# Graph attention over edges sorted by destination, with normalised node outputs

A Trainium2 kernel in raw Bass, and a series of changes to it. Each change is traced through the code, then its result is given.

The kernel projects node features into key, value and query tables, each split into three bf16 parts, and counts edges to give each one a place in an order grouped by source tile. For each `it` it picks table rows with one-hot matmuls, copies them into `payload` on the scalar engine and scatters them from gpsimd into `rows_dram`, whose tail blocks the sync engine has first filled from `pad_rows`. For each `j` it loads `BPI` sorted blocks, forms clipped scores, takes `Exp`, and adds the weighted sums into `acc`, with the work on block `k` staggered over steps by `lagged`. Five instruction streams run side by side, ordered against each other by counting semaphores, and single or double buffers such as `rows_bank`, `dst_rows` and `masked` are released by such counts. A final stage divides by the weights, normalises and stores.

## The inputs

The reference program's inputs, by name, type and shape:

~~~text
x: float32 [6250, 96]
src: int32 [200000]
dst: int32 [200000]
L0_gnn_qW: float32 [96, 96]
L0_gnn_kW: float32 [96, 96]
L0_gnn_vW: float32 [96, 96]
~~~

## The kernel

This version passes the check below. Parts that the changes do not touch are left out, as marked.

~~~python
from contextlib import ExitStack
import concourse.bass as bass
from concourse import mybir
ALU = mybir.AluOpType
ACT = mybir.ActivationFunctionType
AX = mybir.AxisListType
F32 = mybir.dt.float32
BF16 = mybir.dt.bfloat16
I32 = mybir.dt.int32
U32 = mybir.dt.uint32
P = 128
HEADS = 4
CLIP = 10.0
EPS_W = 1e-8
EPS_LN = 1e-5
ROWS_IT = 16
GROUP = 8
UNIT = 4
PARTS = (32, 34, 32)
BPI = 6
TURN = 7
TSLOT = 4
BLK = 4
WROW = 196
TAG = 192
# ... lines 26 to 41 left out
def segments(rows, alone, begins):
    runs = []
    for row in rows:
        last = runs[-1][-1] if runs else None
        if (last and not (alone(row) or alone(last) or begins(row))
                and all((a is None) == (b is None) and (a is None or b == a + 1) for a, b in zip(last, row))):
            runs[-1].append(row)
        else:
            runs.append([row])
    return [(r[0], len(r)) for r in runs]
def gnn_program(nc, x, src, dst, wq, wk, wv, out):
    N, D = x.shape
    E = src.shape[0]
    DH = D // HEADS
    NPART = len(PARTS)
    NT = -(-N // P)
    NB = NT + 1
    FULL_NT = N // P
    NREST = N - FULL_NT * P
    NTAB = (NT + 1) * P
    EIT = ROWS_IT * P
    ITERS = sum(PARTS)
    IT0 = [sum(PARTS[:p]) for p in range(NPART)]
    EFULL = E // EIT
    EREST = E - EFULL * EIT
    BROWS = BLK * P
    GITERS = [-(-(n * EIT // BROWS + NT) // BPI) for n in PARTS]
    J0 = [sum(GITERS[:p]) for p in range(NPART)]
    JS = sum(GITERS)
    NBLK = JS * BPI
    SORTED = NBLK * BROWS
    GROUPS = ROWS_IT // GROUP
    BATCHES = 2 * GROUPS
    UNITS = ROWS_IT // UNIT
    PAIRS = ROWS_IT // 2
    KVS = 3
    STEPS = max(BPI, UNITS + 1, BATCHES + 1)
    FAR = 1 << 20
    AW = D + HEADS
# ... lines 81 to 83 left out
    CHUNKS = [(NT * c // 4, NT * (c + 1) // 4) for c in range(4)]
    TI = FULL_NT // TSLOT
    before, rows = timetable(PARTS, GITERS, TI)
    kv3 = nc.dram_tensor("kv3_table", (NTAB, 3 * 2 * D), BF16).ap()
    rows_dram = nc.dram_tensor("sorted_rows", (SORTED, WROW), F32).ap()
    base_tmp = nc.dram_tensor("base_tmp", (ITERS, GROUPS), I32).ap()
    over_tmp = nc.dram_tensor("over_tmp", (ITERS, 1), F32).ap()
    with ExitStack() as ctx:
        def sb(name, shape, dt):
            return ctx.enter_context(nc.sbuf_tensor(name, shape, dt))
        def sem(name):
            return ctx.enter_context(nc.semaphore(name))
        def sems(name, n):
            return [sem(f"{name}{i}") for i in range(n)]
# ... lines 98 to 146 left out
        WORK = 15800
# ... lines 148 to 185 left out
        def ps(name, shape):
            return ctx.enter_context(nc.psum_tensor(name, shape, F32))
# ... lines 188 to 261 left out
        sum_made = sems("sum_made", BPI)
        acc_made = sems("acc_made", BPI)
        square_made = sem("square_made")
        centered = sem("centered")
        y_made = sem("y_made")
        stored = sem("stored")
        NCONST = 20
        def lagged(s, lag, j, j1, drain=False):
            if s >= lag:
                return None if drain or s - lag >= BPI else (s - lag, j1)
            return None if isinstance(j, int) and j == 0 else (s - lag + BPI, j)
        def one_free(eng, sem_list, k, j, j1):
            if k:
                eng.wait_ge(sem_list[k - 1], j1)
            elif not (isinstance(j, int) and j == 0):
                eng.wait_ge(sem_list[-1], j)
        def slot_free(eng, sem_list, n, slots, it, it1):
            if n >= slots:
                eng.wait_ge(sem_list[n - slots], it1)
            elif not (isinstance(it, int) and it == 0):
                eng.wait_ge(sem_list[max(m for m in range(len(sem_list)) if m % slots == n)], it)
        def plus(eng, v, by):
            return v + by if isinstance(v, int) else eng.snap(v + by)
        def times(eng, v, by, more=0):
            return v * by + more if isinstance(v, int) else eng.snap(v * by + more)
        def loop(eng, n, emit):
            emit(0)
            with eng.Fori(0, n - 1) as i:
                emit(eng.snap(i + 1))
        COUNTED = ITERS * GROUPS
        def alone(row):
            return 0 in row
        def begins(row):
            return row[0] in IT0 or row[1] in J0 or (row[2] is not None and 2 * row[2] in IT0)
        def run(eng, rows, emit, enter=None, begins=begins):
            for first, n in segments(rows, alone, begins):
                if enter:
                    enter(*first)
                if n == 1:
                    emit(*first)
                else:
                    with eng.Fori(0, n) as i:
                        emit(*(None if v is None else eng.snap(i + v) for v in first))
        def words(eng, regs, table, at, top):
            eng.reg_load(regs, table[0:1, bass.ds(at, len(regs))])
            return [eng.snap(x, min_val=0, max_val=top) for x in regs]
        block = ctx.enter_context(nc.Block())
        @block.gpsimd
        def _(pool):
            pool.memset(ident_f[:], 0.0).then_inc(consts, 1)
            pool.memset(ident_b[:], 0.0).then_inc(consts, 1)
            pool.memset(below_b[:], 1.0).then_inc(consts, 1)
            pool.wait_ge(consts, 3)
            for m in (ident_f, ident_b):
                pool.affine_select(out=m[:], in_=m[:], compare_op=ALU.not_equal, fill=1.0, base=0,
                                   pattern=[[-1, P]], channel_multiplier=1).then_inc(consts, 1)
            pool.affine_select(out=below_b[:], in_=below_b[:], compare_op=ALU.is_gt, fill=0.0, base=0,
                               pattern=[[1, P]], channel_multiplier=-1).then_inc(consts, 1)
            pool.memset(last3[:], 0.0).then_inc(consts, 1)
            pool.memset(q3[:, FULL_NT:NT + 1], 0.0).then_inc(consts, 1)
            for held, pattern, by in ((node_col, [[P, 2]], 1), (node_row, [[1, P], [0, BLK]], 0),
                                      (tile_row, [[1, NB], [0, GROUP]], 0)):
                pool.iota(held[:], pattern, base=0, channel_multiplier=by,
                          allow_small_or_imprecise_dtypes=True).then_inc(consts, 1)
            pool.memset(pad_rows[:], 0.0).then_inc(consts, 1)
            pool.wait_ge(consts, 12)
            pool.memset(pad_rows[:, :, TAG:TAG + 1], -1.0).then_inc(consts, 1)
            pool.memset(ones_b[:], 1.0).then_inc(consts, 1)
            pool.memset(zeros_b[:], 0.0).then_inc(consts, 1)
            pool.memset(one_row[:], 1.0).then_inc(consts, 1)
            pool.memset(acc[:], 0.0).then_inc(consts, 1)
            pool.memset(payload[:, :, TAG:WROW], 0.0).then_inc(consts, 1)
            pool.memset(x_all[:, FULL_NT, :], 0.0).then_inc(consts, 1)
            pool.memset(base[:, :, NT:NB], float(FAR)).then_inc(consts, 1)
            pool.wait_ge(kept_edges, 2 * ROWS_IT)
            pool.iota(blk_iota[0:1, :], [[1, NBLK]], base=0, channel_multiplier=0,
                      allow_small_or_imprecise_dtypes=True).then_inc(consts, 1)
            pool.wait_ge(flag_made, 1)
            over = pool.value_load(flag_i[0:1, 0:1], min_val=0, max_val=1)
            pool.wait_ge(table_out, 16 * FULL_NT)
            pool.wait_ge(rest_out, 32)
            last_place = pool.to_reg(SORTED - 1)
            last_row = pool.to_reg(NTAB - 1)
            def scatter(u, it1):
                pool.wait_ge(payload_made[2 * u + 1], it1)
                pool.sem_inc(pool_turn, 1)
                for k in range(UNIT * u, UNIT * (u + 1)):
                    pool.indirect_dma_start(
                        out=rows_dram, out_offset=bass.IndirectOffsetOnAxis(ap=place_now[:, k:k + 1], axis=0),
                        in_=payload[:, k, :], in_offset=None,
                        bounds_check=last_place, oob_is_err=False).then_inc(scattered[u], 16)
            def fast(it):
                it1 = pool.snap(it + 1)
                it2 = pool.snap(it * 2 + 2)
                for u in range(UNITS):
                    if u % 2 == 0:
                        pool.wait_ge(tags_made[u // 2], it2)
                    scatter(u, it1)
            COUNTS = 3
            def slow(it):
                it1 = pool.snap(it + 1)
                it2 = pool.snap(it * 2 + 2)
                for g in range(GROUPS):
# ... lines 365 to 367 left out
                    for u in range(2 * g, 2 * g + 2):
                        pool.wait_ge(payload_made[2 * u + 1], it1)
                    pool.wait_ge(tags_made[g], it2)
                    pool.tensor_copy(dst_now[:], dst_col[:, bass.ds(it, 1), g * GROUP:(g + 1) * GROUP]
# ... lines 372 to 383 left out
                    pool.wait_ge(slow_step, added)
                    pool.tensor_tensor(to, to, far_rows[:, :, 2, :], ALU.add).then_inc(slow_step, 1)
                    pool.wait_ge(slow_step, summed)
                    for u in range(2 * g, 2 * g + 2):
                        scatter(u, it1)
            def spread(one):
                for p in range(NPART):
                    pool.wait_ge(tails_out[p], 16 * NT)
                    with pool.Fori(IT0[p], IT0[p] + PARTS[p]) as it:
                        one(it)
# ... lines 394 to 398 left out
        def _(sp):
            sp.wait_ge(edge_pads, 2)
            for flat, held in ((src, edge_i), (dst, dest_i)):
                sp.dma_start(held[0:EFULL, :], flat[0:EFULL * EIT].rearrange("(i e) -> i e", e=EIT)
                             ).then_inc(edges_in, 16)
                sp.dma_start(held[EFULL:EFULL + 1, 0:EREST],
                             flat[EFULL * EIT:E].rearrange("(i e) -> i e", i=1)).then_inc(edges_in, 16)
            for n, w in enumerate((wk, wv, wq)):
                sp.dma_start(weights[:, n * D:(n + 1) * D], w).then_inc(loads, 16)
            tail_regs = [sp.alloc_register(f"tail{k}") for k in range(TURN)]
            lo_regs = [sp.alloc_register(f"window{g}") for g in range(GROUPS)]
            start_regs = [sp.alloc_register(f"start{k}") for k in range(BPI)]
            rows_of_block = rows_dram.rearrange("(b p k) w -> b p k w", p=P, k=BLK)
            def of_block(b):
                return rows_of_block[bass.ds(b, 1)].rearrange("b p k w -> (b p) k w")
            def table_rows(at, parts, done):
                sp.dma_start(kv3[at, :].rearrange("p (a b) -> p a b", a=3), parts[:, :, 0:2 * D]
                             ).then_inc(done, 16)
            def outs(j):
                for s in range(TSLOT):
                    sp.wait_ge(low_made, times(sp, j, TSLOT, s + 1))
                    table_rows(bass.ds(j * (TSLOT * P) + s * P, P), parts3[:, s], table_out)
            def features(j):
                for s in range(TSLOT):
                    if not isinstance(j, int):
                        sp.wait_ge(xT_made, j)
                    sp.dma_start(x_in[:, s, :], x[bass.ds(j * (TSLOT * P) + s * P, P), :]
                                 ).then_inc(x_loaded, 16)
                if not isinstance(j, int):
                    outs(sp.snap(j - 1))
            def pad_tails(at, regs, p):
                for b in words(sp, regs, tail_i, at, NBLK - 1):
                    sp.dma_start(of_block(b), pad_rows[:]).then_inc(tails_out[p], 16)
            def features_and_tails(j):
                features(j)
                if isinstance(j, int):
                    sp.wait_ge(consts, NCONST)
                    sp.wait_ge(tables_made, 1)
                pad_tails(times(sp, j, TSLOT), tail_regs[0:TSLOT], 0)
            loop(sp, TI, features_and_tails)
            pad_tails(FULL_NT, tail_regs[0:1], 0)
            sp.wait_ge(xT_made, TI)
            sp.dma_start(x_in[0:NREST, 0, :], x[FULL_NT * P:N, :]).then_inc(x_loaded, 16)
            outs(TI - 1)
            sp.wait_ge(low_made, FULL_NT + 1)
            table_rows(slice(FULL_NT * P, NT * P), last3, rest_out)
            sp.wait_ge(consts, NCONST)
            sp.dma_start(kv3[NT * P:NTAB, :], zeros_b[:]).then_inc(rest_out, 16)
            sp.dma_start(x_all[:, 0:FULL_NT, :], x[0:FULL_NT * P, :].rearrange("(t p) d -> p t d", p=P)
                         ).then_inc(loads, 16)
            sp.dma_start(x_all[0:NREST, FULL_NT, :], x[FULL_NT * P:N, :]).then_inc(loads, 16)
            def with_tails(row):
                it, j, *_ = row
                if it is None:
                    return it, j, None
                p = max(q for q in range(NPART) if IT0[q] <= it)
                n = it - IT0[p]
                return it, j, (p + 1) * TURN + n if p + 1 < NPART and n < TURN else None
            sp.wait_ge(table_out, 16 * FULL_NT)
            sp.wait_ge(rest_out, 32)
            sp.wait_ge(base_in, 32)
            part = [0]
            def enter(it, j, n):
                if n is not None:
                    part[0] = n // TURN
                if j in J0:
                    p = J0.index(j)
                    for u in range(UNITS):
                        sp.wait_ge(scattered[u], 16 * UNIT * (IT0[p] + PARTS[p]))
            def emit(it, j, n):
                def window_of(g, lo):
                    if not (isinstance(it, int) and it == 0):
                        sp.wait_ge(kv_made[4 * g + 3], it)
                    sp.dma_start(window[:, g].rearrange("p a b -> p (a b)"), kv3[bass.ds(lo, P), :]
                                 ).then_inc(window_in[g], 16)
                def load(k, b):
                    if not (isinstance(j, int) and j == 0):
                        sp.wait_ge(msg_made[k], j)
                    sp.dma_start(blk[:, k], of_block(b)).then_inc(blk_in[k], 16)
                if it is not None:
                    los = words(sp, lo_regs, base_i, it * GROUPS, N - 1)
                    window_of(0, los[0])
                if j is not None:
                    starts = words(sp, start_regs, start_i, j * BPI, NBLK - 1)
                    for k in range(2):
                        load(k, starts[k])
                if it is not None:
                    window_of(1, los[1])
                if j is not None:
                    for k in range(2, BPI):
                        load(k, starts[k])
                if n is not None:
                    pad_tails(times(sp, n, TURN), tail_regs, part[0])
            sp_rows = [with_tails(row) for row in rows]
            run(sp, sp_rows, emit, enter,
                begins=lambda row: row[0] in IT0 or row[1] in J0 or (row[2] is not None and row[2] % TURN == 0))
            for c, (lo, hi) in enumerate(CHUNKS):
                sp.wait_ge(y_made, c + 1)
                full = min(hi, FULL_NT)
                sp.dma_start(out[lo * P:full * P, :].rearrange("(t p) d -> p t d", p=P),
                             acc[:, lo:full, 0:D]).then_inc(stored, 16)
                if hi == NT:
                    sp.dma_start(out[FULL_NT * P:N, :], acc[0:NREST, FULL_NT, 0:D]).then_inc(stored, 16)
            sp.wait_ge(stored, 16 * (len(CHUNKS) + 1))
        @block.scalar
        def _(act):
# ... lines 505 to 509 left out
            act.dma_start(overs_f[:], over_tmp.rearrange("(o a) b -> o (a b)", o=1)).then_inc(base_in, 16)
            act.wait_ge(consts, NCONST)
            def high(s, j, n, parts):
                act.wait_ge(proj_made, times(act, j, TSLOT, s + 1))
                act.activation(parts[0:n, 0, :], proj_ps[s][0:n, :], ACT.Copy).then_inc(high_made, 1)
            def keep_q(s, j, n, parts, to):
                act.wait_ge(low_made, times(act, j, TSLOT, s + 1))
                act.activation(to, parts[0:n, :, 2 * D:3 * D], ACT.Copy).then_inc(q_kept, 1)
            def enter(it, j, r, t):
                if it == 0:
                    act.wait_ge(xT_made, TI + 1)
                    act.activation(xT[0:D, 0, 0:NREST], xT_ps[:, 0, 0:NREST], ACT.Copy).then_inc(xT_kept, 1)
                    high(0, TI, NREST, last3)
                    keep_q(0, TI, NREST, last3, q3[0:NREST, FULL_NT])
                if it in IT0:
                    p = IT0.index(it)
                    act.wait_ge(place_made, 2 * (IT0[p] + PARTS[p]))
            def emit(it, j, r, t, drain=False):
                if it is not None:
                    it1, it64 = plus(act, it, 1), times(act, it, 16 * UNIT)
                    here = bass.ds(it, 1)
                if j is not None:
                    j1, j16 = plus(act, j, 1), times(act, j, 16, 16)
                for s in range(STEPS):
                    if t is not None:
                        if s == 1:
                            act.wait_ge(xT_made, plus(act, t, 1))
                            act.activation(xT[0:D], xT_ps, ACT.Copy).then_inc(xT_kept, 1)
                        if s == 2:
                            if not isinstance(t, int):
                                act.wait_ge(table_out, times(act, t, 16 * TSLOT))
                            for q in range(TSLOT):
                                high(q, t, P, parts3[:, q])
                        if s == 4:
                            for q in range(TSLOT):
                                keep_q(q, t, P, parts3[:, q],
                                       q3[:, bass.ds(times(act, t, TSLOT, q), 1), :, :].rearrange("p o a d -> p (o a) d"))
                    if it is not None and s < UNITS:
                        act.wait_ge(spread_rows[s], it1)
                        slot_free(act, pick_made, s, 2, it, it1)
                        act.activation(dst_rows[:, s % 2], rows_bank[:], ACT.Copy).then_inc(rows_kept[s], 1)
                    if j is not None:
                        if at := lagged(s, 3, j, j1, drain):
                            k, n = at
                            act.wait_ge(clip_made[k], n)
                            act.activation(msg[:, k, :, D:AW], clipped[:, k], ACT.Exp).then_inc(exp_made[k], 1)
                        if at := lagged(s, 0, j, j1, drain):
                            k, n = at
                            act.wait_ge(blk_in[k], j16)
                            act.activation(tags[:, k, :].unsqueeze(2), blk[:, k, :, TAG:TAG + 1], ACT.Copy
                                           ).then_inc(tag_made[k], 1)
                    if it is not None and s in (0, 2):
                        g = s // 2
                        cols = slice(g * GROUP, (g + 1) * GROUP)
                        if not (isinstance(it, int) and it == 0):
                            act.wait_ge(scattered[2 * g], it64)
                            act.wait_ge(scattered[2 * g + 1], it64)
                        act.activation(place_now[:, cols], place[:, here, cols].rearrange("p a b -> p (a b)"),
                                       ACT.Copy).then_inc(tags_made[g], 1)
                        act.activation(payload[:, cols, TAG:TAG + 1].rearrange("p a b -> p (a b)"),
                                       src_node[:, here, cols].rearrange("p a b -> p (a b)"), ACT.Copy
                                       ).then_inc(tags_made[g], 1)
                    if j is not None:
                        if at := lagged(s, 1, j, j1, drain):
                            k, n = at
                            act.wait_ge(turned_made[k], n)
                            act.activation(hot_T[:, k], turned, ACT.Copy).then_inc(hotT_made[k], 1)
                            act.wait_ge(hot_made[k], n)
                            act.activation(hot_f[:, k], hot[:, k].rearrange("p n b -> p b n"), ACT.Copy)
                    if it is not None and 1 <= s <= UNITS:
                        for n in (2 * s - 2, 2 * s - 1):
                            act.wait_ge(kv_made[n], it1)
                            act.activation(payload[:, 2 * n:2 * n + 2, 0:2 * D],
                                           kv_bank[n % KVS][:, 0:4 * D].rearrange("p (b d) -> p b d", b=2),
                                           ACT.Copy).then_inc(payload_made[n], 1)
            run(act, before + rows, emit, enter)
            emit(None, JS, None, None, drain=True)
            for c, (lo, hi) in enumerate(CHUNKS):
                act.wait_ge(centered, c + 1)
                act.activation(sq_all[:, lo:hi, :], acc[:, lo:hi, 0:D], ACT.Square).then_inc(square_made, 1)
            act.wait_ge(centered, len(CHUNKS) + 1)
            act.activation(stat[:, 3, :], stat[:, 2, :], ACT.Sqrt).then_inc(square_made, 1)
        @block.tensor
        def _(pe):
            pe.wait_ge(consts, NCONST)
            pe.wait_ge(edges_f, 2)
            for n in range(2 * ROWS_IT):
# ... lines 597 to 619 left out
            mm.then_inc(tilerow_made, 1)
            pe.wait_ge(tables_made, 1)
            pe.wait_ge(loads, 48)
            def turn(s, n, last):
                mm = pe.transpose(xT_ps[:, s, 0:n], x_in[0:n, s, :], ident_f[0:n, 0:n])
                if last:
                    mm.then_inc(xT_made, 1)
            def project(s, j, n):
                if not (isinstance(j, int) and j == 0):
                    pe.wait_ge(split_step, times(pe, j, 2 * TSLOT, s + 1 - 2 * TSLOT))
                pe.matmul(proj_ps[s][0:n, :], xT[0:D, s, 0:n], weights[:], start=True, stop=True
                          ).then_inc(proj_made, 1)
            pe.wait_ge(local_made, GROUPS)
            tile_regs = [pe.alloc_register(f"tile{k}") for k in range(BPI)]
            part = [0]
            def enter(it, j, r, t):
                if r is not None and 2 * r in IT0:
                    part[0] = IT0.index(2 * r)
                if it == 0:
                    pe.wait_ge(xT_kept, TI)
                    pe.wait_ge(x_loaded, 16 * (FULL_NT + 1))
                    turn(0, NREST, True)
                    pe.wait_ge(xT_kept, TI + 1)
                    project(0, TI, NREST)
                    pe.wait_ge(split_step, 2 * FULL_NT + 2)
                    pe.wait_ge(q_kept, FULL_NT + 1)
                if j == 0:
                    pe.wait_ge(masked_made, ITERS * GROUPS)
                    pe.wait_ge(carry_made, ITERS * GROUPS + NPART)
            def emit(it, j, r, t, drain=False):
                if it is not None:
                    it1, it16 = plus(pe, it, 1), times(pe, it, 16, 16)
                    sel = ident_b[0:ITERS, bass.ds(it, 1)].to_broadcast([ITERS, P])
                if j is not None:
                    j1 = plus(pe, j, 1)
                    LQ = 2
# ... lines 656 to 661 left out
                def total(h):
                    pe.wait_ge(hits_made, times(pe, r, BATCHES, COUNTED + h + 1))
                    pe.wait_ge(carry_made, times(pe, r, BATCHES, h + part[0] + 1))
                    for c in range(GROUP):
                        mm = pe.matmul(totals, ones_b[:], hits[:, h, :, c:c + 1].rearrange("p t c -> p (t c)"),
                                       start=(c == 0), stop=(c == GROUP - 1))
                    mm.then_inc(totals_made, 1)
                def rank(h):
                    now = hits[:, h]
                    to = ranks[h % 2].rearrange("p (t c) -> p t c", c=GROUP)
                    if h >= 2 or not isinstance(r, int) or r:
                        pe.wait_ge(masked_made, times(pe, r, BATCHES, h - 1))
                    pe.matmul(to, below_b[:], now, start=True, stop=False)
                    for c in range(GROUP - 1):
                        pe.matmul(to[:, :, c + 1:], ones_b[:],
                                  now[:, :, c:c + 1].to_broadcast([P, NB, GROUP - 1 - c]),
                                  start=False, stop=False)
                    pe.matmul(to, ident_f[:], carry[:, h].unsqueeze(2).to_broadcast([P, NB, GROUP]),
                              start=False, stop=True).then_inc(ranks_made, 1)
                for s in range(STEPS):
                    if t is not None and s == 0:
                        if not isinstance(t, int):
                            pe.wait_ge(xT_kept, t)
                        pe.wait_ge(x_loaded, times(pe, t, 16 * TSLOT, 16 * TSLOT))
                        for q in range(TSLOT):
                            turn(q, P, q == TSLOT - 1)
# ... lines 688 to 691 left out
                    if it is not None and s < UNITS:
                        u = s
                        slot_free(pe, rows_kept, u, 1, it, it1)
                        pe.matmul(rows_bank[:], sel,
                                  dst_local[0:ITERS, UNIT * u:UNIT * (u + 1), :].rearrange("p a b -> p (a b)"),
                                  start=True, stop=True).then_inc(spread_rows[u], 1)
                    if j is not None:
                        if at := lagged(s, 2, j, j1, drain):
# ... lines 700 to 702 left out
                            for b in range(BLK):
                                for a in range(3):
                                    mm = pe.matmul(picked_q[:, b, :], hot_T[:, k, b, :],
                                                   q3[:, bass.ds(tiles[s], 1), a, :].rearrange("p a d -> p (a d)"),
                                                   start=(a == 0), stop=(a == 2))
                            mm.then_inc(q_made[k], 1)
                        if at := lagged(s, 1, j, j1, drain):
                            k, n = at
# ... lines 711 to 715 left out
                    if it is not None and 1 <= s <= UNITS:
                        u = s - 1
                        pe.wait_ge(pick_made[u], it1)
                        if u % 2 == 0:
                            pe.wait_ge(window_in[u // 2], it16)
# ... lines 721 to 744 left out
        def _(dve):
            step = [0]
            def link(ins):
                step[0] += 1
                ins.then_inc(dve_step, 1)
                dve.wait_ge(dve_step, step[0])
# ... lines 751 to 779 left out
            dve.tensor_scalar(flag_i[:], flag_f[:], float(P - 1), None, ALU.is_gt).then_inc(flag_made, 1)
            dve.wait_ge(consts, NCONST)
            def hit(q, row, h):
                dve.tensor_tensor(hits[:, q], src_tile[:, bass.ds(row, 1), h * GROUP:(h + 1) * GROUP]
                                  .to_broadcast([P, NB, GROUP]), tile_row[:], ALU.is_equal).then_inc(hits_made, 1)
            for p in range(NPART):
                first = IT0[p] // 2
                def pair(i, fresh=False):
                    for q in range(4):
                        if not fresh:
                            dve.wait_ge(count_used, dve.snap(i * 4 + (4 * first + q + 1 - 4)))
                        hit(q, i * 2 + (IT0[p] + q // 2), q % 2)
# ... lines 792 to 799 left out
                dve.tensor_reduce(count[:, p, :], hist[:, 0:NT * GROUP].rearrange("p (t c) -> p t c", c=GROUP),
                                  AX.X, ALU.add).then_inc(count_made, 1)
            dve.wait_ge(count_made, NPART)
            link(dve.tensor_copy(count_i[:], count[:]))
# ... lines 804 to 823 left out
            for p in range(NPART):
                link(dve.tensor_copy(tile_f[0:1, J0[p] * BPI:(J0[p] + GITERS[p]) * BPI],
                                     tile_ps[p][:, 0:GITERS[p] * BPI]))
            dve.wait_ge(consts, NCONST + 1)
            link(dve.tensor_copy(tile_i[:], tile_f[0:1]))
            link(dve.tensor_scalar(live_f[0:1], tile_f[0:1], float(NT), None, ALU.is_lt))
# ... lines 830 to 832 left out
            def first_rest(s, made, n, parts):
                dve.wait_ge(proj_made, made)
                dve.wait_ge(high_made, made)
                dve.tensor_tensor(rest[0:n, s, :], proj_ps[s][0:n, :], parts[0:n, 0, :], ALU.subtract
                                  ).then_inc(split_step, 1)
            def second(s, done, n, parts):
                dve.wait_ge(split_step, done)
                dve.tensor_copy(parts[0:n, 1, :], rest[0:n, s, :]).then_inc(split_step, 1)
            def third(s, done, n, parts):
                dve.wait_ge(split_step, done)
                dve.tensor_tensor(parts[0:n, 2, :], rest[0:n, s, :], parts[0:n, 1, :], ALU.subtract
                                  ).then_inc(low_made, 1)
            acc_regs = [dve.alloc_register(f"tile{k}") for k in range(BPI)]
            part = [0]
            def enter(it, j, r, t):
                if it == 0:
                    first_rest(0, FULL_NT + 1, NREST, last3)
                    second(0, 2 * FULL_NT + 1, NREST, last3)
                    third(0, 2 * FULL_NT + 2, NREST, last3)
                if r is not None and 2 * r in IT0:
                    part[0] = IT0.index(2 * r)
                    if part[0]:
                        dve.wait_ge(carry_made, BATCHES * r + part[0])
                    dve.tensor_copy(carry[:, 0], base[:, part[0], :]).then_inc(carry_made, 1)
            def emit(it, j, r, t, drain=False):
                LA = 4
# ... lines 859 to 868 left out
                def batch(h):
                    return times(dve, r, 2, h // GROUPS)
                def add_totals(h):
                    dve.wait_ge(totals_made, times(dve, r, BATCHES, h + 1))
                    dve.wait_ge(carry_made, times(dve, r, BATCHES, h + part[0] + 1))
                    dve.tensor_tensor(carry[:, (h + 1) % BATCHES], carry[:, h], totals, ALU.add
                                      ).then_inc(carry_made, 1)
                def mask(h):
                    dve.wait_ge(ranks_made, times(dve, r, BATCHES, h + 1))
                    if h >= 2 or not isinstance(r, int) or r:
                        dve.wait_ge(place_made, times(dve, r, BATCHES, h - 1))
                    dve.tensor_tensor(masked[:, h % 2].rearrange("p t c -> p (t c)"), ranks[h % 2],
                                      hits[:, h].rearrange("p t c -> p (t c)"), ALU.mult).then_inc(masked_made, 1)
                def places(h):
                    g = h % GROUPS
                    dve.wait_ge(masked_made, times(dve, r, BATCHES, h + 1))
                    dve.tensor_reduce(place[:, bass.ds(batch(h), 1), g * GROUP:(g + 1) * GROUP]
                                      .rearrange("p a c -> p (a c)"),
                                      masked[:, h % 2].rearrange("p t c -> p c t"), AX.X, ALU.add
                                      ).then_inc(place_made, 1)
                for s in range(STEPS):
                    if r is not None:
# ... lines 891 to 909 left out
                    if it is not None and s < UNITS:
                        u = s
                        dve.wait_ge(rows_kept[u], it1)
                        slot_free(dve, kv_made[1::2], u, 2, it, it1)
                        dve.tensor_scalar(pick[:, u % 2], dst_rows[:, u % 2], node_col[:, 0:1], None, ALU.is_equal
                                          ).then_inc(pick_made[u], 1)
                    if j is not None:
                        if at := lagged(s, 3, j, j1, drain):
                            k, n = at
                            dve.wait_ge(exp_made[k], n)
                            dve.tensor_tensor(
                                msg[:, k, :, 0:D].rearrange("p b (h f) -> p b h f", h=HEADS),
                                blk[:, k, :, D:2 * D].rearrange("p b (h f) -> p b h f", h=HEADS),
                                msg[:, k, :, D:AW].unsqueeze(3).to_broadcast([P, BLK, HEADS, DH]),
                                ALU.mult).then_inc(msg_made[k], 1)
                        if at := lagged(s, 2, j, j1, drain):
                            k, n = at
                            dve.wait_ge(q_made[k], n)
                            dve.tensor_tensor(qk[:, k], picked_q, blk[:, k, :, 0:D], ALU.mult
                                              ).then_inc(qk_made[k], 1)
                        if at := lagged(s, LA, j, j1, drain):
                            k, n = at
                            dve.wait_ge(sum_made[k], n)
                            one_free(dve, acc_made, k, j, n)
                            now = acc[:, bass.ds(tiles[s], 1), :].rearrange("p a d -> p (a d)")
                            dve.tensor_tensor(now, now, sums, ALU.add).then_inc(acc_made[k], 1)
                    if r is not None:
                        if 2 <= s <= BATCHES + 1:
                            mask(s - 2)
                        if 3 <= s <= BATCHES + 2:
                            places(s - 3)
                    if j is not None and (at := lagged(s, 2, j, j1, drain)):
                        k, n = at
                        dve.wait_ge(qk_made[k], n)
                        dve.tensor_reduce(score[:, k], qk[:, k].rearrange("p b (h f) -> p (b h) f", h=HEADS),
                                          AX.X, ALU.add).then_inc(score_made, 1)
                        dve.wait_ge(score_made, times(dve, j, BPI, k + 1 if s >= 2 else k + 1 - BPI))
                        dve.tensor_scalar(clipped[:, k].rearrange("p b h -> p (b h)"), score[:, k], -CLIP, CLIP,
                                          ALU.max, ALU.min).then_inc(clip_made[k], 1)
                if r is not None:
                    for h in range(STEPS - 3, BATCHES):
                        places(h)
            run(dve, before + rows, emit, enter)
            emit(None, JS, None, None, drain=True)
            dve.wait_ge(acc_made[BPI - 1], JS)
            link(dve.tensor_scalar(inv, acc[:, 0:NT, D:AW], EPS_W, None, ALU.add))
            link(dve.reciprocal(inv, inv))
# ... lines 957 to 978 left out
_INS = ["x", "src", "dst", "L0_gnn_qW", "L0_gnn_kW", "L0_gnn_vW"]
def kernel(**inputs):
# ... lines 981 to 985 left out
    for name in _INS:
        a = np.ascontiguousarray(inputs[name])
        arrays[f"in_{name}"] = a
        args.append(nc.dram_tensor(f"in_{name}", a.shape, mybir.dt.from_np(a.dtype), kind="ExternalInput").ap())
    x, src, dst, wq, wk, wv = args
    out = nc.dram_tensor("out", arrays["in_x"].shape, F32, kind="ExternalOutput").ap()
# ... lines 992 to 995 left out
~~~

## The check

Each version is built for the chip and then run in the instruction-level simulator with its race detector on. The run must end, and the outputs must be finite and agree with the reference within bounds. A version can fail by a data race (a PSUM bank conflict among them), a semaphore race, a deadlock, NaN or inf, wrong values, a read of memory that it has not written, or a refusal by the build. The simulator fills memory that was never written with NaN and refuses most reads of bytes that still belong to an earlier tile.

## Change 1, to the kernel above

~~~diff
--- before.py
+++ after.py
@@ -405,12 +405,6 @@
                              flat[EFULL * EIT:E].rearrange("(i e) -> i e", i=1)).then_inc(edges_in, 16)
             for n, w in enumerate((wk, wv, wq)):
                 sp.dma_start(weights[:, n * D:(n + 1) * D], w).then_inc(loads, 16)
-            tail_regs = [sp.alloc_register(f"tail{k}") for k in range(TURN)]
-            lo_regs = [sp.alloc_register(f"window{g}") for g in range(GROUPS)]
-            start_regs = [sp.alloc_register(f"start{k}") for k in range(BPI)]
-            rows_of_block = rows_dram.rearrange("(b p k) w -> b p k w", p=P, k=BLK)
-            def of_block(b):
-                return rows_of_block[bass.ds(b, 1)].rearrange("b p k w -> (b p) k w")
             def table_rows(at, parts, done):
                 sp.dma_start(kv3[at, :].rearrange("p (a b) -> p a b", a=3), parts[:, :, 0:2 * D]
                              ).then_inc(done, 16)
@@ -426,17 +420,7 @@
                                  ).then_inc(x_loaded, 16)
                 if not isinstance(j, int):
                     outs(sp.snap(j - 1))
-            def pad_tails(at, regs, p):
-                for b in words(sp, regs, tail_i, at, NBLK - 1):
-                    sp.dma_start(of_block(b), pad_rows[:]).then_inc(tails_out[p], 16)
-            def features_and_tails(j):
-                features(j)
-                if isinstance(j, int):
-                    sp.wait_ge(consts, NCONST)
-                    sp.wait_ge(tables_made, 1)
-                pad_tails(times(sp, j, TSLOT), tail_regs[0:TSLOT], 0)
-            loop(sp, TI, features_and_tails)
-            pad_tails(FULL_NT, tail_regs[0:1], 0)
+            loop(sp, TI, features)
             sp.wait_ge(xT_made, TI)
             sp.dma_start(x_in[0:NREST, 0, :], x[FULL_NT * P:N, :]).then_inc(x_loaded, 16)
             outs(TI - 1)
@@ -447,6 +431,15 @@
             sp.dma_start(x_all[:, 0:FULL_NT, :], x[0:FULL_NT * P, :].rearrange("(t p) d -> p t d", p=P)
                          ).then_inc(loads, 16)
             sp.dma_start(x_all[0:NREST, FULL_NT, :], x[FULL_NT * P:N, :]).then_inc(loads, 16)
+            tail_regs = [sp.alloc_register(f"tail{k}") for k in range(TURN)]
+            lo_regs = [sp.alloc_register(f"window{g}") for g in range(GROUPS)]
+            start_regs = [sp.alloc_register(f"start{k}") for k in range(BPI)]
+            rows_of_block = rows_dram.rearrange("(b p k) w -> b p k w", p=P, k=BLK)
+            def of_block(b):
+                return rows_of_block[bass.ds(b, 1)].rearrange("b p k w -> (b p) k w")
+            def pad_tails(n, p):
+                for b in words(sp, tail_regs, tail_i, n * TURN, NBLK - 1):
+                    sp.dma_start(of_block(b), pad_rows[:]).then_inc(tails_out[p], 16)
             def with_tails(row):
                 it, j, *_ = row
                 if it is None:
@@ -454,6 +447,9 @@
                 p = max(q for q in range(NPART) if IT0[q] <= it)
                 n = it - IT0[p]
                 return it, j, (p + 1) * TURN + n if p + 1 < NPART and n < TURN else None
+            sp.wait_ge(tables_made, 1)
+            with sp.Fori(0, TURN) as i:
+                pad_tails(i, 0)
             sp.wait_ge(table_out, 16 * FULL_NT)
             sp.wait_ge(rest_out, 32)
             sp.wait_ge(base_in, 32)
@@ -488,7 +484,7 @@
                     for k in range(2, BPI):
                         load(k, starts[k])
                 if n is not None:
-                    pad_tails(times(sp, n, TURN), tail_regs, part[0])
+                    pad_tails(n, part[0])
             sp_rows = [with_tails(row) for row in rows]
             run(sp, sp_rows, emit, enter,
                 begins=lambda row: row[0] in IT0 or row[1] in J0 or (row[2] is not None and row[2] % TURN == 0))
@@ -875,8 +871,6 @@
                                       ).then_inc(carry_made, 1)
                 def mask(h):
                     dve.wait_ge(ranks_made, times(dve, r, BATCHES, h + 1))
-                    if h >= 2 or not isinstance(r, int) or r:
-                        dve.wait_ge(place_made, times(dve, r, BATCHES, h - 1))
                     dve.tensor_tensor(masked[:, h % 2].rearrange("p t c -> p (t c)"), ranks[h % 2],
                                       hits[:, h].rearrange("p t c -> p (t c)"), ALU.mult).then_inc(masked_made, 1)
                 def places(h):
~~~

The change moves the first part's tail padding out of the feature loop into a later loop of `TURN` passes, and drops the wait on `place_made` from `mask`. Two things are to be checked: whether `tails_out[0]` reaches the `16 * NT` that `spread` waits for, and whether each half of `masked` has been read by `places` before `mask` writes it again.

`with sp.Fori(0, TURN) as i:` calls `pad_tails(i, 0)` seven times, and each call loads `len(tail_regs)` = 7 words at `n * TURN`. That is words 0 to 48, or 49 stores of 16. Parts 1 and 2 are padded the same way, by seven rows with `n < TURN` of seven stores each, against the same `16 * NT`, so NT is 49 and `tails_out[0]` reaches 784. The waits on `consts` and `tables_made` stand ahead of the loop. This place holds.

`masked` has two halves, chosen by `h % 2`. The vector engine runs `mask(s - 2)` and then `places(s - 3)`: step 2 writes half 0, step 3 reads it in `places(0)`, and step 4 writes half 0 again in `mask(2)`. At r = 0 the wait left in `mask(2)` is `ranks_made` at 3. `rank(2)` itself waits for `masked_made` at 1, which is the end of `mask(0)` and not of `places(0)`.

No remaining wait of `mask` carries `place_made`. The Trainium skill's VectorE page states that the DRAIN between operations is no data-visibility fence, so queue position does not order the pair. The write of `masked` in `mask(2)` races with the read in `places(0)`.

Verdict: it fails with a data race.

Result: the version failed with a data race.

~~~text
RaceCondition: Single-core race (core 0)
WRITE(masked) without proper synchronization with prior op READ(masked) which is DVE instruction #301, but this WRITE is only synchronized with DVE instructions through #299.
Prior Instruction I-5305 : DVE TensorReduce wait:S[masked_made]>=1 out=[dt.float32@bits_i_set:[[1568, 128], [1, 8]]] in=[dt.float32@masked_set:[[800, 128], [1, 8], [8, 50]]] op=AluOpType.add axis=AxisListType.X  update:S[place_made]++1
Current Instruction I-5318 : DVE TensorTensor wait:S[ranks_made]>=3 out=[dt.float32@masked_set:[[800, 128], [1, 400]]] in=[dt.float32@rank_bank_set:[[512, 128], [1, 400]], dt.bfloat16@hits_set+800:[[1600, 128], [1, 400]]] op=AluOpType.mult  update:S[masked_made]++1
~~~

## Change 2, to the kernel above

~~~diff
--- before.py
+++ after.py
@@ -574,14 +574,20 @@
                             k, n = at
                             act.wait_ge(turned_made[k], n)
                             act.activation(hot_T[:, k], turned, ACT.Copy).then_inc(hotT_made[k], 1)
+                        if at := lagged(s, 2, j, j1, drain):
+                            k, n = at
                             act.wait_ge(hot_made[k], n)
                             act.activation(hot_f[:, k], hot[:, k].rearrange("p n b -> p b n"), ACT.Copy)
-                    if it is not None and 1 <= s <= UNITS:
-                        for n in (2 * s - 2, 2 * s - 1):
+                    if it is not None and 2 <= s <= UNITS + 1:
+                        for n in (2 * s - 4, 2 * s - 3):
                             act.wait_ge(kv_made[n], it1)
                             act.activation(payload[:, 2 * n:2 * n + 2, 0:2 * D],
                                            kv_bank[n % KVS][:, 0:4 * D].rearrange("p (b d) -> p b d", b=2),
                                            ACT.Copy).then_inc(payload_made[n], 1)
+                    if it is not None and s < UNITS:
+                        act.wait_ge(spread_rows[s], it1)
+                        slot_free(act, pick_made, s, 2, it, it1)
+                        act.activation(dst_rows[:, s % 2], rows_bank[:], ACT.Copy).then_inc(rows_kept[s], 1)
             run(act, before + rows, emit, enter)
             emit(None, JS, None, None, drain=True)
             for c, (lo, hi) in enumerate(CHUNKS):
@@ -630,6 +636,7 @@
                 pe.matmul(proj_ps[s][0:n, :], xT[0:D, s, 0:n], weights[:], start=True, stop=True
                           ).then_inc(proj_made, 1)
             pe.wait_ge(local_made, GROUPS)
+            LQ = 3
             tile_regs = [pe.alloc_register(f"tile{k}") for k in range(BPI)]
             part = [0]
             def enter(it, j, r, t):
~~~

The change delays the `hot_f` and `payload` copies on the scalar engine by one step, adds a `dst_rows` copy at the end of each step `s < UNITS`, and defines `LQ = 3` outside `emit`. Two things are to be checked: whether `hot_f[:, k]` is written before the matmul that reads it, and whether `rows_kept[s]` rises by what its waiters count per iteration.

The `hot_f[:, k]` copy carries no increment of its own. At lag 2 it is queued in step k + 2, still one step before the `Exp` of the same k at lag 3, so it keeps its place ahead of `exp_made[k]`. `LQ = 3` is never seen by `emit`, which assigns its own `LQ = 2`.

The `dst_rows` copy at the head of the step is still there, so every step `s < UNITS` now holds two. In iteration 0, step 0, both write `dst_rows[:, 0]`. The second repeats the waits of the first: `spread_rows[0]` at 1 is already met, and `slot_free` with n = 0 and `it` = 0 emits nothing. No wait covers the completion of the first copy, so the second write of `dst_rows` is unordered behind the first on the scalar engine. That is a data race.

Two more faults follow. After the first copy `rows_kept[0]` is 1, which lets the tensor engine refill `rows_bank` for unit 1 while the second copy reads it. `rows_kept[s]` also rises by 2 per iteration against waits of `it1`, so from iteration 1 a waiter can be released before that iteration's first copy. The double write lies on one engine and stands already in step 0.

Verdict: it fails with a data race.

Result: the version failed with a data race.

~~~text
RaceCondition: Single-core race (core 0)
WRITE(dst_rows) without proper synchronization with prior op WRITE(dst_rows) which is Activation instruction #116, but this WRITE is only synchronized with Activation instructions through #115.
Prior Instruction I-1599 : ACT Activation wait:S[spread_rows0]>=1 out=[dt.bfloat16@dst_rows_set:[[1024, 128], [1, 512]]] in=[dt.float32@rows_bank_set:[[512, 128], [1, 512]], 0, 1, 0] func=ActivationFunctionType.Copy  update:S[rows_kept0]++1
Current Instruction I-1603 : ACT Activation wait:S[spread_rows0]>=1 out=[dt.bfloat16@dst_rows_set:[[1024, 128], [1, 512]]] in=[dt.float32@rows_bank_set:[[512, 128], [1, 512]], 0, 1, 0] func=ActivationFunctionType.Copy  update:S[rows_kept0]++1
~~~

## Change 3, to the kernel above

~~~diff
--- before.py
+++ after.py
@@ -405,12 +405,6 @@
                              flat[EFULL * EIT:E].rearrange("(i e) -> i e", i=1)).then_inc(edges_in, 16)
             for n, w in enumerate((wk, wv, wq)):
                 sp.dma_start(weights[:, n * D:(n + 1) * D], w).then_inc(loads, 16)
-            tail_regs = [sp.alloc_register(f"tail{k}") for k in range(TURN)]
-            lo_regs = [sp.alloc_register(f"window{g}") for g in range(GROUPS)]
-            start_regs = [sp.alloc_register(f"start{k}") for k in range(BPI)]
-            rows_of_block = rows_dram.rearrange("(b p k) w -> b p k w", p=P, k=BLK)
-            def of_block(b):
-                return rows_of_block[bass.ds(b, 1)].rearrange("b p k w -> (b p) k w")
             def table_rows(at, parts, done):
                 sp.dma_start(kv3[at, :].rearrange("p (a b) -> p a b", a=3), parts[:, :, 0:2 * D]
                              ).then_inc(done, 16)
@@ -426,17 +420,7 @@
                                  ).then_inc(x_loaded, 16)
                 if not isinstance(j, int):
                     outs(sp.snap(j - 1))
-            def pad_tails(at, regs, p):
-                for b in words(sp, regs, tail_i, at, NBLK - 1):
-                    sp.dma_start(of_block(b), pad_rows[:]).then_inc(tails_out[p], 16)
-            def features_and_tails(j):
-                features(j)
-                if isinstance(j, int):
-                    sp.wait_ge(consts, NCONST)
-                    sp.wait_ge(tables_made, 1)
-                pad_tails(times(sp, j, TSLOT), tail_regs[0:TSLOT], 0)
-            loop(sp, TI, features_and_tails)
-            pad_tails(FULL_NT, tail_regs[0:1], 0)
+            loop(sp, TI, features)
             sp.wait_ge(xT_made, TI)
             sp.dma_start(x_in[0:NREST, 0, :], x[FULL_NT * P:N, :]).then_inc(x_loaded, 16)
             outs(TI - 1)
@@ -447,6 +431,15 @@
             sp.dma_start(x_all[:, 0:FULL_NT, :], x[0:FULL_NT * P, :].rearrange("(t p) d -> p t d", p=P)
                          ).then_inc(loads, 16)
             sp.dma_start(x_all[0:NREST, FULL_NT, :], x[FULL_NT * P:N, :]).then_inc(loads, 16)
+            tail_regs = [sp.alloc_register(f"tail{k}") for k in range(TURN)]
+            lo_regs = [sp.alloc_register(f"window{g}") for g in range(GROUPS)]
+            start_regs = [sp.alloc_register(f"start{k}") for k in range(BPI)]
+            rows_of_block = rows_dram.rearrange("(b p k) w -> b p k w", p=P, k=BLK)
+            def of_block(b):
+                return rows_of_block[bass.ds(b, 1)].rearrange("b p k w -> (b p) k w")
+            def pad_tails(n, p):
+                for b in words(sp, tail_regs, tail_i, n * TURN, NBLK - 1):
+                    sp.dma_start(of_block(b), pad_rows[:]).then_inc(tails_out[p], 16)
             def with_tails(row):
                 it, j, *_ = row
                 if it is None:
@@ -454,6 +447,9 @@
                 p = max(q for q in range(NPART) if IT0[q] <= it)
                 n = it - IT0[p]
                 return it, j, (p + 1) * TURN + n if p + 1 < NPART and n < TURN else None
+            sp.wait_ge(tables_made, 1)
+            with sp.Fori(0, TURN) as i:
+                pad_tails(i, 0)
             sp.wait_ge(table_out, 16 * FULL_NT)
             sp.wait_ge(rest_out, 32)
             sp.wait_ge(base_in, 32)
@@ -488,7 +484,7 @@
                     for k in range(2, BPI):
                         load(k, starts[k])
                 if n is not None:
-                    pad_tails(times(sp, n, TURN), tail_regs, part[0])
+                    pad_tails(n, part[0])
             sp_rows = [with_tails(row) for row in rows]
             run(sp, sp_rows, emit, enter,
                 begins=lambda row: row[0] in IT0 or row[1] in J0 or (row[2] is not None and row[2] % TURN == 0))
~~~

The change takes the first part's tail padding out of the feature loop and issues it after the table stores, in a loop of `TURN` passes. Two things are to be checked: whether `pad_rows` and `tail_i` are complete before `pad_tails` reads them, and whether the passes cover every tail block so that `tails_out[0]` reaches `16 * NT`.

`pad_rows` is written by gpsimd's two memsets, the twelfth and thirteenth increments of `consts`. The sync engine waits for `consts` at `NCONST` = 20 before it stores `zeros_b`, and that line precedes the new loop. `tail_i` is covered by `sp.wait_ge(tables_made, 1)`, the wait that stood before its first read in the feature loop. That wait cannot stall: the tensor engine passes its own wait on `tables_made` before any `turn`, and the sync engine has by then waited for `xT_made` at `TI`. Both sources are complete when `pad_tails` reads them.

The old form issued `TSLOT` stores in each of `TI` passes and one more at word `FULL_NT`. The new one makes 7 passes of 7 words at `n * TURN`, words 0 to 48. Parts 1 and 2 already take 7 × 7 stores each against the same `16 * NT`, from row `n` = 7 upward, that is word 49, so NT is 49 and the ranges meet without overlap.

49 stores of 16 give 784. Only these calls use index 0, since `n // TURN` is 1 or 2 in the rows. `spread` thus starts scattering after every tail store of part 0 has landed.

Verdict: it passes the check.

Result: the version passed the check.

## Change 4, on top of change 3

~~~diff
--- before.py
+++ after.py
@@ -447,9 +447,6 @@
                 p = max(q for q in range(NPART) if IT0[q] <= it)
                 n = it - IT0[p]
                 return it, j, (p + 1) * TURN + n if p + 1 < NPART and n < TURN else None
-            sp.wait_ge(tables_made, 1)
-            with sp.Fori(0, TURN) as i:
-                pad_tails(i, 0)
             sp.wait_ge(table_out, 16 * FULL_NT)
             sp.wait_ge(rest_out, 32)
             sp.wait_ge(base_in, 32)
~~~

The change removes the sync engine's wait on `tables_made` and the loop that calls `pad_tails(i, 0)`. Two things are to be checked: whether `tails_out[0]` reaches the `16 * NT` for which `spread` waits, and whether `start_i` and `tail_i` are complete before `words` loads registers from them.

`spread` opens part 0 with `pool.wait_ge(tails_out[p], 16 * NT)`, and NT is 49, so the count must be 784. In the version it starts from, the 784 came from `pad_tails(i, 0)`. The remaining call is `pad_tails(n, part[0])`, where `with_tails` gives `n` from `(p + 1) * TURN` upward, so `part[0]` is 1 or 2. `tails_out[0]` stays 0 and gpsimd issues no scatter.

The other engines finish iteration 0, which has no wait on `scattered`. In iteration 1, step 0, the scalar engine raises `rows_kept[0]` to 2, then waits for `scattered[0]` at 64, which is 0. Its step 1 copy is never issued, so `rows_kept[1]` stays 1. The vector engine needs it at 2 for unit 1, and the tensor engine needs it at 2 before unit 2's matmul, ahead of the products that raise `kv_made[3]`. The sync engine, in iteration 2, waits for `kv_made[3]` at 2. The other four engines stand behind gpsimd, which waits for stores nobody issues: a deadlock.

For the register loads, the tensor engine passes `pe.wait_ge(tables_made, 1)` before any `turn`, and the sync engine has waited for `xT_made` at `TI`. That chain still puts the loads behind `tables_made`.

Verdict: it deadlocks.

Result: the version deadlocked.

~~~text
DeadlockException: Deadlock detected!
simulate(): machine quiescent with 7 timeline(s) still parked — deadlock:
  The program has branches, so an instruction said to be still to come may never run.
  Core 0: PL is stuck at I-100 (RegisterMove): tails_out0 (Sem135) is 0 and must be >= 784. Nothing found on this core adds to it.
  Core 0: PE is stuck at I-2985 (Matmult, kernel.py:688): rows_kept1 (Sem145) is 1 and must be >= 2. ACT I-1582 (Activation, kernel.py:543) would add 1, but comes 6 instructions after I-1569, where ACT is stuck; 6 more instructions would add to it.
  Core 0: ACT is stuck at I-1569 (EventSemaphore, just before kernel.py:560): scattered0 (Sem170) is 0 and must be >= 64. PL I-113 (DMACopy, kernel.py:349) would add 16, but comes 5 instructions after I-100, where PL is stuck; 23 more instructions would add to it.
[cut]
~~~
